# A change to a kernel

A Trainium2 kernel in raw Bass. Each change is traced through the code before it is run; then its result is given, and at the end why.

## The inputs

From the reference program:

~~~python
kernel_name = 'mk_sandwich_d2_jaxref_r8_82e15a'
~~~

The reference program's inputs, by name, type and shape:

~~~text
L0_attn_x: float32 [4, 1024, 128]
L0_attn_Wq: float32 [128, 128]
L0_attn_Wk: float32 [128, 128]
L0_attn_Wv: float32 [128, 128]
L0_attn_Wo: float32 [128, 128]
L0_ffn_centroids: float32 [8, 128]
L0_ffn_ln_g: float32 [8, 128]
L0_ffn_ln_b: float32 [8, 128]
L0_ffn_w1: float32 [8, 512, 128]
L0_ffn_b1: float32 [8, 512]
L0_ffn_w2: float32 [8, 128, 512]
L0_ffn_b2: float32 [8, 128]
L1_attn_W_qkv: float32 [128, 384]
L1_attn_b_qkv: float32 [384]
L1_attn_W_proj: float32 [128, 128]
L1_attn_b_proj: float32 [128]
L1_ffn_ln_scale: float32 [128]
L1_ffn_ln_bias: float32 [128]
L1_ffn_attn_w: float32 [128, 128]
L1_ffn_attn_b: float32 [128]
L1_ffn_gate_w: float32 [8, 128]
L1_ffn_w1: float32 [8, 128, 512]
L1_ffn_b1: float32 [8, 512]
L1_ffn_w2: float32 [8, 512, 128]
L1_ffn_b2: float32 [8, 128]
L1_ffn_next_w: float32 [128, 128]
L1_ffn_next_b: float32 [128]
~~~

## The kernel

This version passes the check below. Parts that the changes do not touch are left out, as marked.

~~~python
# ... lines 1 to 5 stand in the diff
B, S = 4, 1024
TB = S // P
T = B * TB
H, HD = 16, 8
GH = 4
G = H // GH
E0, F0 = 8, 512
FC = F0 // P
EPS = 1e-5
STOP = 99
SCALE = HD ** -0.5
LOW = -3.0e38
F32 = mybir.dt.float32
BF16 = mybir.dt.bfloat16
I32 = mybir.dt.int32
U32 = mybir.dt.uint32
ALU = mybir.AluOpType
ACT = mybir.ActivationFunctionType
AX = mybir.AxisListType
class Scope:
    def __init__(self, nc, ctx, phase=""):
        self.nc, self.ctx, self.phase = nc, ctx, phase
    def sb(self, name, shape, dt=F32):
        return self.ctx.enter_context(self.nc.sbuf_tensor(self.phase + name, shape, dt))
    def ps(self, name, shape, dt=F32):
        return self.ctx.enter_context(self.nc.psum_tensor(self.phase + name, shape, dt))
    def sem(self, name):
        return self.ctx.enter_context(self.nc.semaphore(self.phase + name))
def project_heads(nc, io, keep):
    X, ident, Q4, K4, Vg = keep["X"], keep["ident"], keep["Q4"], keep["K4"], keep["Vg"]
    tri = keep["tri"]
    with ExitStack() as ctx:
        m = Scope(nc, ctx, "p1_")
        W = m.sb("l0_w", [P, 5, D])
# ... lines 40 to 51 left out
        bank = [m.ps(f"proj{i}", [P, S]) for i in range(4)]
        s_x, s_w = m.sem("x_loaded"), m.sem("w_loaded")
# ... lines 54 to 63 left out
        apart = keep["apart"]
        block = ctx.enter_context(nc.Block())
        @block.sync
        def _(sp):
            sp.dma_start(X[:, :, :], io["x"].rearrange("b (t p) d -> p (b t) d", p=P)).then_inc(s_x, 16)
# ... lines 69 to 79 left out
        def _(pool):
            pool.memset(ident[:, :], 0.0).then_inc(s_ident, 1)
# ... lines 82 to 84 left out
            pool.memset(tri[:, :], 0.0).then_inc(s_z, 1)
# ... lines 86 to 89 left out
            pool.memset(Q4[64:P, :, :, :].bitcast(F32), 0.0).then_inc(s_z, 1)
            pool.memset(K4[64:P, :, :, :].bitcast(F32), 0.0).then_inc(s_z, 1)
            pool.wait_ge(s_z, 4)
            pool.memset(K4[96:99, :, :, :], 1.0).then_inc(s_z, 1)
            pool.wait_ge(s_z, 5)
            with pool.Fori(0, B) as b:
                for w in range(2):
# ... lines 97 to 102 left out
                    pool.sem_inc(apart["pool"], 1)
# ... lines 104 to 106 left out
        def _(dve):
# ... lines 108 to 110 left out
            dve.wait_ge(s_x, 16)
            dve.wait_ge(s_w, 32)
            with dve.Fori(0, B) as b:
                for t in range(TB):
                    dve.bn_stats(stats[:, t, :], X[:, bass.ds(b * TB + t, 1), :].rearrange("p a d -> p (a d)")).then_inc(s_stat, 1)
                dve.wait_ge(s_stat, TB * b + TB + 2)
                dve.sem_inc(apart["dve"], 1)
# ... lines 118 to 120 left out
                dve.tensor_scalar(var[:, :], mv[:, :, 1], EPS, None, ALU.add).then_inc(s_var, 1)
# ... lines 122 to 124 left out
                for t in range(TB):
                    dve.tensor_scalar(xn[:, t, :], X[:, bass.ds(b * TB + t, 1), :].rearrange("p a d -> p (a d)"),
                                      mv[:, t, 0:1], rstd[:, t:t + 1], ALU.subtract, ALU.mult).then_inc(s_xn, 1)
                for w in range(2):
                    dve.wait_ge(s_proj, 4 * b + 2 * w + 1)
                    dve.tensor_tensor(part_c[:, w, :], bank[(1, 3)[w]][:, :], rope[:, 0, :], ALU.mult).then_inc(s_c, 1)
                    dve.wait_ge(s_proj, 4 * b + 2 * w + 2)
                    dve.tensor_tensor(part_s[:, w, :], bank[(2, 0)[w]][:, :], rope[:, 1, :], ALU.mult).then_inc(s_s, 1)
                    dve.wait_ge(s_s, 2 * b + w + 1)
                    dve.wait_ge(s_c, 2 * b + w + 1)
                    dve.tensor_tensor(rot[:, w, :], part_c[:, w, :], part_s[:, w, :], ALU.add).then_inc(s_rot, 1)
                dve.wait_ge(s_r1, 2 * b + 2)
        @block.scalar
        def _(act):
            with act.Fori(0, B) as b:
# ... lines 140 to 142 left out
                act.activation(xnT[:, :], bank[0][:, :], ACT.Copy).then_inc(s_xnT, 1)
                for w in range(2):
                    act.wait_ge(s_rot, 2 * b + w + 1)
                    act.activation(split[:, w, 0, :], rot[:, w, :], ACT.Copy).then_inc(s_p1, 1)
                    act.wait_ge(s_r1, 2 * b + w + 1)
                    act.activation(split[:, w, 1, :], rest[:, w, 0, :], ACT.Copy).then_inc(s_p2, 1)
                act.wait_ge(s_v, b + 1)
                for g in range(G):
                    act.activation(Vg[:, bass.ds(b * G + g, 1), :, :].rearrange("p a t r -> p (a t) r"),
                                   bank[1][:, :].rearrange("p (t g r) -> p t g r", t=TB, g=G)[:, :, g, :],
                                   ACT.Copy).then_inc(s_vout, 1)
# ... lines 154 to 156 left out
        def _(pe):
# ... lines 158 to 160 left out
            with pe.Fori(0, B) as b:
                pe.wait_ge(s_xn, TB * b + TB)
                for t in range(TB):
                    tr = pe.transpose(bank[0][:, t * P:(t + 1) * P], xn[:, t, :], ident[:, :])
                tr.then_inc(s_tr, 1)
                pe.wait_ge(s_xnT, b + 1)
                for j, k in ((0, 1), (1, 2), (2, 3), (3, 0)):
                    for c in range(2):
                        mm = pe.matmul(bank[k][:, c * 512:(c + 1) * 512], W[:, j, :], xnT[:, c * 512:(c + 1) * 512],
                                       start=True, stop=True)
                    mm.then_inc(s_proj, 1)
                pe.wait_ge(s_c, 2 * b + 1)
                for t in range(TB):
                    mm = pe.matmul(bank[1][:, t * P:(t + 1) * P], xnT[:, t * P:(t + 1) * P], W[:, 4, :],
                                   start=True, stop=True)
                mm.then_inc(s_v, 1)
                pe.wait_ge(s_vout, G * b + G)
# ... lines 178 to 188 stand in the diff
    q0 = max(c * 512, kb * P)
    return q0, (c + 1) * 512 - q0
def causal_attention(nc, io, keep):
    ident, Q4, K4, Vg, Vone, tri = (keep[k] for k in ("ident", "Q4", "K4", "Vg", "Vone", "tri"))
    NB = G * NS
    with ExitStack() as ctx:
        m = Scope(nc, ctx, "p2_")
        PT = m.sb("probs", [P, 3, GH, 512])
        rowmax = m.sb("rowmax", [P, 2, GH, TB])
        half_max = m.sb("half_max", [P, 2, GH, 4])
        negmax = m.sb("negmax", [GH * TB, P])
        max_rest = m.sb("max_rest", [GH * TB, 2, P])
# ... lines 201 to 209 stand in the diff
        s_pv = m.sem("pv_done")
        s_sq, s_max = m.sem("score_rows_ready"), m.sem("maxima_done")
        s_mt, s_neg = m.sem("maxima_transposed"), m.sem("maxima_negated")
        s_sp = m.sem("maxima_split_steps")
        s_row = m.sem("maxima_rows_stored")
        s_v = m.sem("v_group_ready")
        s_o = m.sem("o_evacuated")
        s_oout = [m.sem(f"o_stored{c}") for c in range(2)]
        apart = keep["apart"]
# ... lines 219 to 223 left out
        def load(sp, b, g):
            n = b * G + g
            for i in range(3):
                for j in range(3):
                    r = 24 * i + 8 * j
                    for dst, src, part in ((Q4, io["q_parts"], i), (K4, io["k_parts"], j)):
                        rows = src.rearrange("i b (g h d) s -> i d (b g) h s", g=G, h=GH)[part, :, bass.ds(n, 1), :, :]
# ... lines 231 to 233 left out
        def _(sp):
# ... lines 235 to 238 left out
            def max_rows(n, buf):
                sp.wait_ge(s_sp, 5 * n + 10)
                for i in range(3):
                    sp.dma_start(Q4[96 + i:97 + i, buf, :, :].rearrange("a h (t q) -> a (h t) q", q=P),
# ... lines 243 to 248 left out
            def body(b, last):
                for g in range(G):
# ... lines 251 to 253 left out
                    if not last:
                        sp.wait_ge(s_st, 2 * NS * (b * G + g + 1))
                        load(sp, b + 1, g)
                    store_o(b, g, 1)
            batches(sp, body)
            for c in range(2):
# ... lines 260 to 266 stand in the diff
                q0, w = span(s)
                if s == 0:
                    pe.wait_ge(s_row, 48 * (b * G + g + 1))
# ... lines 270 to 275 stand in the diff
                    mm.then_inc(s_st, 1)
                return [lambda: tile(0), lambda: tile(1)]
            def maxima(b, i):
                g, ms = i // NS % G, i % NS
                b = b + i // NB
                h = ms // 3
                if ms == 0:
                    pe.wait_ge(s_ops[g], OPS * (b + 1))
                def tile(j):
# ... lines 285 to 297 stand in the diff
                c, kb = STEPS[s]
                q0, w = span(s)
                n = b * G + g
                if s == 0:
                    pe.wait_ge(s_v, n + 1)
                if kb == 0:
                    pe.wait_ge(s_o, 2 * n + c + 1)
                if kb >= 4 * c:
                    pe.wait_ge(s_diag, TB * n + kb + 1)
                else:
                    pe.wait_ge(s_exp, 2 * (n * NS + s) + 4)
                for j in range(GH):
                    mm = pe.matmul(o_ps[32 * j:32 * j + 32, q0 - c * 512:512], Vone[:, g % 2, kb, j, :],
                                   PT[:, s % 3, j, 0:w], start=(kb == 0), stop=(kb == 4 * c + 3))
                mm.then_inc(s_pv, 1)
# ... lines 313 to 333 stand in the diff
            def maxima(b, i):
                g, ms = i // NS % G, i % NS
                b = b + i // NB
                h = ms // 3
                n0 = 4 * ((b * G + g) * NS + ms)
                if ms == 0:
# ... lines 340 to 357 stand in the diff
            def body(b, last):
                for i in range(NB):
                    if not (last and i + MAX_LEAD >= NB):
                        maxima(b, i + MAX_LEAD)
            batches(dve, body)
        @block.scalar
        def _(act):
            def exps(b, i):
                s = i % NS
                _, w = span(s)
                n = (b * G) * NS + i
                act.wait_ge(s_pv, n + 1)
                for hp in range(2):
                    act.wait_ge(s_st, 2 * n + hp + 1)
                    act.activation(PT[:, s % 3, 2 * hp:2 * hp + 2, 0:w], st[hp][:, :, 0:w], ACT.Exp,
                                   scale=SCALE).then_inc(s_exp, 1)
# ... lines 374 to 380 stand in the diff
            negate(0)
            for i in range(ST_LEAD):
                exps(0, i)
# ... lines 384 to 393 stand in the diff
                        act.wait_ge(s_pv, b * NB + i + 4)
                        act.wait_ge(s_oout[c], 16 * n + 16)
                        act.activation(o_sb[:, c, :], o_ps[:, :], ACT.Copy).then_inc(s_o, 1)
            batches(act, body)
        @block.gpsimd
        def _(pool):
            def v_group(n, par):
                pool.wait_ge(s_pv, NS * n - NS + 3)
                pool.sem_inc(apart["pool"], 1)
                pool.tensor_copy(Vone[:, par, :, :, 0:HD],
                                 Vg[:, bass.ds(n, 1), :, :].rearrange("p a t (h d) -> p (a t) h d", h=GH)).then_inc(s_v, 1)
                pool.wait_ge(s_v, n + 1)
            def split_max(n, first=False):
                pool.wait_ge(s_neg, n + 2)
                if not first:
                    pool.wait_ge(s_row, 48 * n)
                src = negmax[:, :]
                for i in range(3):
                    pool.sem_inc(apart["pool"], 1)
# ... lines 413 to 418 left out
            def mask(b, i):
                s = i % NS
# ... lines 421 to 423 left out
                pool.wait_ge(s_exp, 2 * (b * NB + i) + 4)
                pool.sem_inc(apart["pool"], 1)
                part = PT[:, s % 3, :, 0:P]
                pool.affine_select(out=part, in_=part, compare_op=ALU.is_ge, fill=0.0, base=0,
                                   pattern=[[0, GH], [1, P]], channel_multiplier=-1).then_inc(s_diag, 1)
                pool.wait_ge(s_diag, TB * G * b + TB * (i // NS) + kb + 1)
            pool.sem_inc(s_pv, 3)
            pool.sem_inc(s_sp, 5)
            pool.tensor_copy(Vone[:, 0, :, :, 0:HD], Vg[:, 0, :, :].rearrange("p t (h d) -> p t h d", h=GH)).then_inc(s_v, 1)
# ... lines 433 to 447 left out
RING = 4
MAXTILES = -(-(T + E0 - 1) // RING) * RING
def merge_heads(nc, io, keep):
    X, ident, XN, XH = keep["X"], keep["ident"], keep["XN"], keep["XH"]
    with ExitStack() as ctx:
        m = Scope(nc, ctx, "p3_")
        Wo = m.sb("wo", [P, D])
        C = m.sb("centroids", [P, E0])
# ... lines 456 to 466 left out
        t_ps = m.ps("t_ps", [P, S])
# ... lines 468 to 470 left out
        s_rc, s_attT, s_y = m.sem("sums_inverted"), m.sem("attT_ready"), m.sem("y_ready")
        s_st = m.sem("ln_steps")
        s_in, s_rt = m.sem("inverse_variance_ready"), m.sem("rstd_ready")
        s_yn, s_x = m.sem("y_normed"), m.sem("x_updated")
# ... lines 475 to 477 left out
        apart = keep["apart"]
# ... lines 479 to 491 left out
        def _(dve):
            dve.wait_ge(s_att, 16 * 2 * B * H)
            with dve.Fori(0, B) as b:
                dve.reciprocal(recip[:, :], sums[:, bass.ds(b, 1), :].rearrange("p a s -> p (a s)")).then_inc(s_rc, 1)
                dve.wait_ge(s_rc, b + 1)
                dve.tensor_tensor(attT[:, :], att[:, bass.ds(b, 1), :].rearrange("p a s -> p (a s)"), recip[:, :],
                                  ALU.mult).then_inc(s_attT, 1)
# ... lines 499 to 564 left out
        def _(pe):
            pe.wait_ge(s_w, 32)
            with pe.Fori(0, B) as b:
                pe.wait_ge(s_attT, b + 1)
                for t in range(TB):
                    mm = pe.matmul(y_ps[:, t, :], attT[:, t * P:(t + 1) * P], Wo[:, :], start=True, stop=True)
                mm.then_inc(s_y, 1)
                pe.wait_ge(s_xn, TB * b + TB)
                for t in range(TB):
                    mm = pe.transpose(t_ps[:, t * P:(t + 1) * P], xn[:, t, :], ident[:, :])
                mm.then_inc(s_tr, 1)
                pe.wait_ge(s_xnT, b + 1)
                for t in range(TB):
                    mm = pe.matmul(a_ps[:, t, :], xnT[:, t * P:(t + 1) * P], C[:, :], start=True, stop=True)
                mm.then_inc(s_a, 1)
def route(nc, io, keep):
    XH, aff, pos, gate, tile_expert = keep["XH"], keep["aff"], keep["pos"], keep["gate"], keep["tile_expert"]
    NE = T * E0
    with ExitStack() as ctx:
        m = Scope(nc, ctx, "p4_")
        top = m.sb("top", [P, T])
# ... lines 586 to 591 left out
        before = m.sb("before", [P, P], BF16)
# ... lines 593 to 599 left out
        first = m.sb("first", [P, E0])
        last = m.sb("last", [P, E0])
# ... lines 602 to 701 left out
def experts(nc, io, keep):
    ident, tile_expert = keep["ident"], keep["tile_expert"]
    with ExitStack() as ctx:
# ... lines 705 to 724 left out
        s_y = m.sem("y_ready")
        s_yo = m.sem("y_kept")
        s_out = [m.sem(f"y_stored{r}") for r in range(RING)]
        apart = keep["apart"]
# ... lines 729 to 768 left out
        def _(pe):
            def transpose(k, r):
                i = k * RING + r
                pe.wait_ge(s_ld[r % RING], 16 * (k + 1 + r // RING))
                pe.wait_ge(s_in, i + 1)
                pe.transpose(x_ps[r % 2][:, :], xs[:, r % RING, :], ident[:, :]).then_inc(s_tr, 1)
            def hidden(k, r):
# ... lines 776 to 779 left out
                for c in range(FC):
                    mm = pe.matmul(h_ps[r % 2][:, c, :], w1[:, r % RING, c * P:(c + 1) * P], xin[:, r % RING, :],
                                   start=True, stop=True)
                mm.then_inc(s_h, 1)
            def output(k, r):
# ... lines 785 to 788 left out
                for c in range(FC):
                    mm = pe.matmul(y_ps[r % 2][:, :], hT[:, r, c, :], W2[:, bass.ds(e, 1), c, :].rearrange("p a d -> p (a d)"),
# ... lines 791 to 805 left out
        def _(act):
            act.sem_inc(s_r, 2 * FC)
            act.wait_ge(s_w, 64)
            def body(k, last):
                for r in range(RING):
# ... lines 811 to 815 left out
                    for c in range(FC):
                        act.activation(hT[:, r, c, :], h_ps[r % 2][:, c, :], ACT.Relu,
                                       bias=small[:, bass.ds(e, 1), 2 + c]).then_inc(s_r, 1)
            rounds(act, body)
        @block.vector
        def _(dve):
            def scale(k, r):
# ... lines 823 to 846 left out
def normalise(dve, s_step, base, apart, rows, stats, mv, var, inv, s_in):
# ... lines 848 to 850 left out
    dve.sem_inc(apart, 1)
# ... lines 852 to 854 left out
    dve.tensor_scalar(var, mv[:, :, 1], EPS, None, ALU.add).then_inc(s_step, 1)
# ... lines 856 to 859 left out
def combine_and_project(nc, io, keep):
    X, XN, ident, gate, pos = (keep[k] for k in ("X", "XN", "ident", "gate", "pos"))
    qT, kT, VP = keep["qT"], keep["kT"], keep["VP"]
    with ExitStack() as ctx:
        m = Scope(nc, ctx, "p6_")
        W = m.sb("w", [P, 4, D])
        bias = m.sb("bias", [P, 3])
# ... lines 867 to 871 left out
        t_ps = m.ps("t_ps", [P, S])
# ... lines 873 to 875 left out
        s_zn, s_x, s_xn = m.sem("z_normed"), m.sem("x_updated"), m.sem("xn_ready")
        s_tr, s_xnT = m.sem("xn_transposed"), m.sem("xnT_ready")
        s_p, s_pe, s_vp, s_vpe = m.sem("projected"), m.sem("projections_kept"), m.sem("vp_ready"), m.sem("vp_kept")
        apart = keep["apart"]
        block = ctx.enter_context(nc.Block())
        @block.sync
        def _(sp):
            sp.dma_start(W[:, :, :], io["l1_w"]).then_inc(s_w, 16)
            sp.dma_start(bias[:, :], io["b_qkv"]).then_inc(s_w, 16)
# ... lines 885 to 890 left out
        def _(dve):
            dve.wait_ge(s_g, 16 * T)
            with dve.Fori(0, B) as b:
                for t in range(TB):
                    dve.scalar_tensor_tensor(out=z[:, t, :], in0=row_tile(back, b, t),
                                             scalar=gate[:, bass.ds(b * TB + t, 1)], in1=row_tile(XN, b, t),
                                             op0=ALU.mult, op1=ALU.add).then_inc(s_z, 1)
                dve.wait_ge(s_z, TB * b + TB)
                dve.sem_inc(apart["dve"], 1)
# ... lines 900 to 902 left out
                for t in range(TB):
                    dve.tensor_scalar(zn[:, t, :], z[:, t, :], mv[:, 0, t, 0:1], rstd[:, 0, t:t + 1],
                                      ALU.subtract, ALU.mult).then_inc(s_zn, 1)
                dve.wait_ge(s_zn, TB * b + TB)
                rows = X[:, bass.ds(b * TB, TB), :]
                dve.tensor_tensor(rows, rows, zn[:, :, :], ALU.add).then_inc(s_x, 1)
                dve.wait_ge(s_x, b + 1)
                dve.sem_inc(apart["dve"], 1)
# ... lines 911 to 913 left out
                for t in range(TB):
                    dve.tensor_scalar(xn[:, t, :], row_tile(X, b, t), mv[:, 1, t, 0:1], rstd[:, 1, t:t + 1],
                                      ALU.subtract, ALU.mult).then_inc(s_xn, 1)
                dve.wait_ge(s_tr, b + 1)
        @block.scalar
        def _(act):
            act.wait_ge(s_w, 32)
            with act.Fori(0, B) as b:
# ... lines 922 to 925 left out
                act.activation(xnT[:, :], t_ps[:, :], ACT.Copy).then_inc(s_xnT, 1)
                for j, dst in ((2, vT[:, :]), (0, qT[:, bass.ds(b * S, S)]), (1, kT[:, bass.ds(b * S, S)])):
                    act.wait_ge(s_p, 3 * b + {2: 1, 0: 2, 1: 3}[j])
                    act.sem_inc(apart["act"], 1)
                    act.activation(dst, p_ps[j][:, :], ACT.Identity, bias=bias[:, j:j + 1]).then_inc(s_pe, 1)
                act.wait_ge(s_vp, b + 1)
                act.sem_inc(apart["act"], 1)
                act.activation(VP[:, bass.ds(b * TB, TB), :], t_ps[:, :].rearrange("p (t d) -> p t d", t=TB),
                               ACT.Copy).then_inc(s_vpe, 1)
        @block.tensor
        def _(pe):
            pe.wait_ge(s_w, 32)
            with pe.Fori(0, B) as b:
                pe.wait_ge(s_xn, TB * b + TB)
                for t in range(TB):
                    mm = pe.transpose(t_ps[:, t * P:(t + 1) * P], xn[:, t, :], ident[:, :])
                mm.then_inc(s_tr, 1)
                pe.wait_ge(s_xnT, b + 1)
                for j in (2, 0, 1):
                    for c in range(2):
                        mm = pe.matmul(p_ps[j][:, c * 512:(c + 1) * 512], W[:, j, :], xnT[:, c * 512:(c + 1) * 512],
                                       start=True, stop=True)
                    mm.then_inc(s_p, 1)
                pe.wait_ge(s_pe, 3 * b + 1)
                for t in range(TB):
                    mm = pe.matmul(t_ps[:, t * P:(t + 1) * P], vT[:, t * P:(t + 1) * P], W[:, 3, :], start=True, stop=True)
# ... lines 952 to 959 stand in the diff
    with ExitStack() as ctx:
        m = Scope(nc, ctx, "p7_")
# ... lines 962 to 972 stand in the diff
        total = m.sb("total", [P, 4])
# ... lines 974 to 986 stand in the diff
        s_pt = m.sem("pT_ready")
        s_y = m.sem("pv_ready")
        s_i = m.sem("sums_inverted")
        s_o = m.sem("rows_out")
        apart = keep["apart"]
        block = ctx.enter_context(nc.Block())
# ... lines 993 to 996 left out
        def ahead(last, i):
            return not (last and i >= TB)
        @block.sync
        def _(sp):
# ... lines 1001 to 1007 left out
            def body(b, last):
                for i in range(TB):
                    if ahead(last, i + 4):
# ... lines 1011 to 1013 left out
        def _(pe):
            def scores(b, i):
                n = b * TB + i
                pe.wait_ge(s_q[i % 4], 16 * (b * (TB // 4) + i // 4 + 1))
                pe.wait_ge(s_x, n + 1)
                for c in range(2):
                    mm = pe.matmul(s_ps[i % 2][:, c * 512:(c + 1) * 512], q[:, i % 4, :],
                                   kT[:, bass.ds((b + i // TB) * S + c * 512, 512)], start=True, stop=True)
                mm.then_inc(s_s, 1)
# ... lines 1023 to 1036 stand in the diff
                                   VP[:, bass.ds((b + i // TB) * TB + k, 1), :].rearrange("p a d -> p (a d)"),
                                   start=(k == 0), stop=(k == TB - 1))
                mm.then_inc(s_y, 1)
            for i in range(QK_LEAD):
                scores(0, i)
            transpose(0, 0)
            pv(0, 0)
            def body(b, last):
                for i in range(TB):
                    if ahead(last, i + PV_LEAD):
                        transpose(b, i + PV_LEAD)
                    if ahead(last, i + QK_LEAD):
                        scores(b, i + QK_LEAD)
                    if ahead(last, i + PV_LEAD):
                        pv(b, i + PV_LEAD)
            batches(pe, body)
        @block.scalar
        def _(act):
# ... lines 1055 to 1139 stand in the diff
                dve.wait_ge(s_o, n + 3)
                dve.reciprocal(inv[:, i % 2:i % 2 + 1], total[:, i % 4:i % 4 + 1]).then_inc(s_i, 1)
                dve.wait_ge(s_i, n + 1)
# ... lines 1143 to 1163 stand in the diff
    X, Y, ident, XA = (keep[k] for k in ("X", "Y", "ident", "XA"))
    with ExitStack() as ctx:
        m = Scope(nc, ctx, "p8_")
        W = m.sb("attn_w", [P, D])
        vec = m.sb("vectors", [P, 3])
        zn, flat, xh = (m.sb(n, [P, TB, D]) for n in ("zn", "flat", "xh"))
        stats, mv = m.sb("stats", [P, 2, TB, 6]), m.sb("mv", [P, 2, TB, 2])
        var, inv, rstd = (m.sb(n, [P, 4, TB]) for n in ("var", "inv", "rstd"))
        hT, fT = m.sb("hT", [P, S]), m.sb("fT", [P, S])
        h_ps, f_ps, a_ps = (m.ps(n, [P, S]) for n in ("h_ps", "f_ps", "a_ps"))
        s_w = m.sem("w_loaded")
        s_st, s_in, s_rt, s_v2 = m.sem("ln_steps"), m.sem("inverse_variance_ready"), m.sem("rstd_ready"), m.sem("var2_steps")
        s_zn, s_x, s_f, s_h = m.sem("y_normed"), m.sem("x_updated"), m.sem("flat_ready"), m.sem("xh_ready")
        s_tr, s_T, s_a, s_xa = m.sem("transposed"), m.sem("transposes_kept"), m.sem("attn_ready"), m.sem("xa_ready")
        apart = keep["apart"]
# ... lines 1179 to 1184 left out
        def _(dve):
            with dve.Fori(0, B) as b:
                k = b * (4 * TB + 2)
                normalise(dve, s_st, k, apart["dve"], lambda t: row_tile(Y, b, t), stats[:, 0], mv[:, 0], var[:, 0, :], inv[:, 0, :], s_in)
                dve.wait_ge(s_rt, 3 * b + 1)
                for t in range(TB):
                    dve.tensor_scalar(zn[:, t, :], row_tile(Y, b, t), mv[:, 0, t, 0:1], rstd[:, 0, t:t + 1],
                                      ALU.subtract, ALU.mult).then_inc(s_zn, 1)
                dve.wait_ge(s_zn, TB * b + TB)
                rows = X[:, bass.ds(b * TB, TB), :]
                dve.tensor_tensor(rows, rows, zn[:, :, :], ALU.add).then_inc(s_x, 1)
                dve.wait_ge(s_x, b + 1)
                dve.sem_inc(apart["dve"], 1)
                normalise(dve, s_st, k + 2 * TB + 1, apart["dve"], lambda t: row_tile(X, b, t), stats[:, 1], mv[:, 1],
                          var[:, 1, :], inv[:, 1, :], s_in)
                dve.wait_ge(s_in, 3 * b + 2)
                dve.tensor_tensor(var[:, 2, :], mv[:, 1, :, 1], inv[:, 1, :], ALU.mult).then_inc(s_v2, 1)
                dve.wait_ge(s_v2, 2 * b + 1)
                dve.tensor_scalar(var[:, 3, :], var[:, 2, :], EPS, None, ALU.add).then_inc(s_v2, 1)
# ... lines 1204 to 1206 left out
                for t in range(TB):
                    dve.tensor_scalar(flat[:, t, :], row_tile(X, b, t), mv[:, 1, t, 0:1], rstd[:, 1, t:t + 1],
                                      ALU.subtract, ALU.mult).then_inc(s_f, 1)
                dve.wait_ge(s_f, TB * b + TB)
                for t in range(TB):
                    dve.tensor_scalar(xh[:, t, :], flat[:, t, :], rstd[:, 2, t:t + 1], None, ALU.mult).then_inc(s_h, 1)
                dve.wait_ge(s_a, b + 1)
                dve.wait_ge(s_T, 2 * b + 2)
                dve.tensor_tensor(XA[:, bass.ds(b * S, S)], a_ps[:, :], fT[:, :], ALU.add).then_inc(s_xa, 1)
                dve.wait_ge(s_xa, b + 1)
        @block.scalar
        def _(act):
            act.wait_ge(s_w, 32)
            with act.Fori(0, B) as b:
# ... lines 1221 to 1224 left out
                act.activation(fT[:, :], f_ps[:, :], ACT.Identity, bias=vec[:, 2:3]).then_inc(s_T, 1)
                act.wait_ge(s_tr, 2 * b + 2)
                act.activation(hT[:, :], h_ps[:, :], ACT.Identity, scale=vec[:, 0:1], bias=vec[:, 1:2]).then_inc(s_T, 1)
                act.wait_ge(s_xa, b + 1)
        @block.tensor
        def _(pe):
            pe.wait_ge(s_w, 32)
            with pe.Fori(0, B) as b:
                for ready, src, dst in ((s_f, flat, f_ps), (s_h, xh, h_ps)):
                    pe.wait_ge(ready, TB * b + TB)
                    for t in range(TB):
                        mm = pe.transpose(dst[:, t * P:(t + 1) * P], src[:, t, :], ident[:, :])
                    mm.then_inc(s_tr, 1)
                pe.wait_ge(s_T, 2 * b + 2)
                for c in range(2):
                    mm = pe.matmul(a_ps[:, c * 512:(c + 1) * 512], W[:, :], hT[:, c * 512:(c + 1) * 512], start=True, stop=True)
                mm.then_inc(s_a, 1)
                pe.wait_ge(s_xa, b + 1)
E1 = 8
CH = B * S // (2 * E1)
CT = CH // P
def static_experts(nc, io, keep):
    XA, Z = keep["XA"], keep["Z"]
    with ExitStack() as ctx:
# ... lines 1249 to 1268 left out
        apart = keep["apart"]
# ... lines 1270 to 1280 left out
        def _(pe):
            def first(k, i):
                n, e = k * E1 + i, i % E1
                pe.wait_ge(s_g, FC * n + FC)
                for c in range(FC):
                    mm = pe.matmul(h_ps[i % 2][:, c, :], W1[:, e, c * P:(c + 1) * P], XA[:, bass.ds(n * CH, CH)],
                                   start=True, stop=True)
                mm.then_inc(s_h, 1)
            def second(k, i):
# ... lines 1290 to 1292 left out
                for c in range(FC):
                    mm = pe.matmul(e_ps[i % 2][:, :], W2[:, e, c, :], hT[:, i % 2, c, :], start=(c == 0), stop=(c == FC - 1))
                mm.then_inc(s_eo, 1)
            def third(k, i):
# ... lines 1297 to 1299 left out
                for t in range(CT):
                    mm = pe.matmul(n_ps[i % 2][:, t, :], eoT[:, i % 2, t * P:(t + 1) * P], Wn[:, :], start=True, stop=True)
# ... lines 1302 to 1337 left out
        def _(dve):
            def expert_bias(k, i):
# ... lines 1340 to 1342 left out
                dve.tensor_scalar(eoT[:, i % 2, :], e_ps[i % 2][:, :], b12[:, e, FC:FC + 1], None, ALU.add).then_inc(s_ek, 1)
# ... lines 1344 to 1349 left out
            def body(k, last):
                for i in range(E1):
# ... lines 1352 to 1356 left out
                    dve.tensor_tensor(pre[:, i % 2, :, :], n_ps[i % 2][:, :, :],
                                      bn[:, :].unsqueeze(1).broadcast_to([P, CT, D]), ALU.add).then_inc(s_nb, 1)
            micro_batches(dve, body)
def finish_rows(nc, io, keep):
    X, Z = keep["X"], keep["Z"]
    with ExitStack() as ctx:
# ... lines 1363 to 1367 left out
        s_zn, s_x, s_out = m.sem("z_normed"), m.sem("x_updated"), m.sem("x_stored")
        apart = keep["apart"]["dve"]
        block = ctx.enter_context(nc.Block())
        @block.vector
        def _(dve):
            with dve.Fori(0, B) as b:
                normalise(dve, s_st, b * (2 * TB + 1), apart, lambda t: row_tile(Z, b, t), stats, mv, var[:, :], inv[:, :], s_in)
                dve.wait_ge(s_rt, b + 1)
                for t in range(TB):
                    dve.tensor_scalar(zn[:, t, :], row_tile(Z, b, t), mv[:, t, 0:1], rstd[:, t:t + 1],
                                      ALU.subtract, ALU.mult).then_inc(s_zn, 1)
                dve.wait_ge(s_zn, TB * b + TB)
                rows = X[:, bass.ds(b * TB, TB), :]
                dve.tensor_tensor(rows, rows, zn[:, :, :], ALU.add).then_inc(s_x, 1)
                dve.wait_ge(s_x, b + 1)
# ... lines 1383 to 1388 left out
        def _(sp):
            with sp.Fori(0, B) as b:
                sp.wait_ge(s_x, b + 1)
                sp.dma_start(io["out"][bass.ds(b, 1), :, :].rearrange("b (t p) d -> p (b t) d", p=P),
                             X[:, bass.ds(b * TB, TB), :]).then_inc(s_out, 16)
            sp.wait_ge(s_out, 16 * B)
def build(nc, io, stop):
    with ExitStack() as ctx:
        m = Scope(nc, ctx)
        apart = {e: m.sem(f"{e}_apart") for e in ("act", "dve", "pool")}
        keep = {"apart": apart, "X": m.sb("X", [P, T, D]), "ident": m.sb("ident", [P, P])}
        with ExitStack() as attn:
            a = Scope(nc, attn)
            keep["tri"] = a.sb("tri", [P, 4 * P])
            keep["Q4"] = a.sb("q_operands", [P, G, GH, S], BF16)
            keep["K4"] = a.sb("k_operands", [P, G, GH, S], BF16)
            keep["Vg"] = a.sb("v_groups", [P, B * G, TB, GH * HD])
            keep["Vone"] = a.sb("v_with_ones", [P, 2, TB, GH, 32])
            project_heads(nc, io, keep)
            causal_attention(nc, io, keep)
        if stop == 2:
            return store(nc, io, keep["X"])
# ... lines 1411 to 1413 left out
        with ExitStack() as moe:
# ... lines 1415 to 1419 left out
            if stop == 3:
                return store(nc, io, keep["X"])
# ... lines 1422 to 1424 left out
        if stop == 6:
            return store(nc, io, keep["X"])
# ... lines 1427 to 1430 left out
        if stop == 8:
            return store(nc, io, keep["X"])
# ... lines 1433 to 1435 left out
def store(nc, io, X):
    with ExitStack() as ctx:
        m = Scope(nc, ctx)
        s = m.sem("stored")
        block = ctx.enter_context(nc.Block())
        @block.sync
        def _(sp):
# ... lines 1443 to 1449 stand in the diff
    turned = [np.asarray(inputs[f"L0_attn_W{k}"]).T for k in "qkvo"]
    Wq, Wk, Wv, Wo = turned
    arrays = {
        "x": np.asarray(inputs["L0_attn_x"]),
        "l0_w": np.stack([Wq, Wq[:, swap], Wk, Wk[:, swap], Wv, Wo], axis=1),
    }
    A = {k: np.asarray(v) for k, v in inputs.items()}
# ... lines 1457 to 1460 left out
    arrays["small"] = np.concatenate([per_row(A["L0_ffn_ln_g"]), per_row(A["L0_ffn_ln_b"]), per_row(A["L0_ffn_b1"])], -1)
    arrays["b2"] = A["L0_ffn_b2"]
    qkv = A["L1_attn_W_qkv"]
    arrays["l1_w"] = np.stack([qkv[:, 0:D], qkv[:, D:2 * D], qkv[:, 2 * D:], A["L1_attn_W_proj"]], 1)
# ... lines 1465 to 1467 left out
    arrays["ffn_vectors"] = np.stack([A["L1_ffn_ln_scale"], A["L1_ffn_ln_bias"], A["L1_ffn_attn_b"]], 1)
    arrays["f_w1"] = A["L1_ffn_w1"].transpose(1, 0, 2)
    arrays["f_w2"] = A["L1_ffn_w2"].reshape(E1, FC, P, D).transpose(2, 0, 1, 3)
    arrays["f_b12"] = np.concatenate([per_row(A["L1_ffn_b1"]), per_row(A["L1_ffn_b2"])], -1)
    arrays["next_w"] = A["L1_ffn_next_w"].T
    arrays["next_b"] = A["L1_ffn_next_b"]
    freq = (1.0 / 10000.0 ** (np.arange(0, HD, 2, dtype=np.float32) / HD)).astype(np.float32)
    angle = np.outer(np.arange(S, dtype=np.float32), freq)
    angle = np.concatenate([angle, angle], -1).T
    sign = np.where(np.arange(HD) % 2 == 0, -1.0, 1.0).astype(np.float32)[:, None]
    arrays["rope"] = np.stack([np.tile(np.cos(angle), (H, 1)), np.tile(np.sin(angle) * sign, (H, 1))], 1).astype(np.float32)
    nc = bacc.Bacc("TRN2", target_bir_lowering=False, num_devices=1)
    io, feed = {}, {}
    for name, a in arrays.items():
        feed["in_" + name] = np.ascontiguousarray(a)
# ... lines 1483 to 1491 left out
~~~

## The check

Each version is built for the chip and then run in the instruction-level simulator with its race detector on. The run must end, and the outputs must be finite and agree with the reference within bounds. A version can fail by a data race, a semaphore race, a deadlock, NaN or inf, wrong values, a read of memory that it has not written, or a refusal by the build. The simulator fills memory that was never written with NaN and refuses most reads of bytes that still belong to an earlier tile. The race detector takes semaphore waits and drains, with what follows from them, as order. Queue order serves between TensorE's matmuls and transposes, except in the row-tile case below; on another engine it does not order a compute instruction's write after an earlier compute instruction's read, whatever the distance. It also counts as data races, when nothing orders them, two engines on one PSUM bank and 32-partition quadrant, reads included; two matmuls from different row tiles of one tiling mode into one bank and quadrant; and two Pool instructions in which different Q7 cores both read or both write the same 16 partitions, the cores being counted from each operand's start partition. A wait on an engine's compute instruction covers its earlier compute instructions. Most reads of SBUF or PSUM bytes last written under another tensor's name are refused, padding included.

## Change 1, to the kernel above

~~~diff
--- before.py
+++ after.py
@@ -1,5 +1,6 @@
 from contextlib import ExitStack
 import concourse.bass as bass
+import numpy as np
 from concourse import mybir
 P = 128
 D = 128
@@ -178,11 +179,11 @@
                 pe.wait_ge(s_s, 2 * b + 2)
 STEPS = [(0, kb) for kb in range(4)] + [(1, kb) for kb in range(8)]
 NS = len(STEPS)
-ST_LEAD, MAX_LEAD = 2, 21
+ST_LEAD, MAX_LEAD = 2, 23
 MAX_STEPS = [
-    [(0, 0, 128, "only"), (1, 0, 256, "only"), (2, 0, 384, "only"), (3, 0, 512, "only")],
-    [(4, 0, 512, "first"), (5, 0, 512, "first"), (4, 512, 128, "last"), (5, 512, 256, "last")],
-    [(6, 0, 512, "first"), (7, 0, 512, "first"), (6, 512, 384, "last"), (7, 512, 512, "last")],
+    [(6, 0, 512, "first"), (0, 0, 128, "only"), (7, 0, 512, "first"), (2, 0, 384, "only")],
+    [(4, 0, 512, "first"), (5, 0, 512, "first"), (1, 0, 256, "only"), (5, 512, 256, "last")],
+    [(3, 0, 512, "only"), (4, 512, 128, "last"), (7, 512, 512, "last"), (6, 512, 384, "last")],
 ]
 def span(step):
     c, kb = STEPS[step]
@@ -201,9 +202,9 @@
         max_parts = m.sb("max_parts", [GH * TB, 3, P], BF16)
         o_sb = m.sb("o_sb", [P, 2, 512])
         st = [m.ps(f"st{i}", [P, 2, 512]) for i in range(2)]
-        sq = [m.ps(f"sq{i}", [P, 512]) for i in range(2)]
+        sq = [m.ps(f"sq{i}", [P, 512]) for i in range(3)]
         o_ps = m.ps("o_ps", [P, 512])
-        mt = m.ps("mt", [P, 512])
+        mt = st[1][0:GH * TB, 1, 0:P]
         s_ops = [m.sem(f"operands_loaded{g}") for g in range(G)]
         s_st, s_exp = m.sem("scores_ready"), m.sem("exps_done")
         s_diag = m.sem("diagonal_masked")
@@ -260,7 +261,8 @@
                 sp.wait_ge(s_oout[c], 16 * (B * G + 1))
         @block.tensor
         def _(pe):
-            def scores(b, i):
+            def scores(b, i, last=False):
+                final = last and i // NS == G - 1
                 g, s = i // NS % G, i % NS
                 b = b + i // NB
                 c, kb = STEPS[s]
@@ -270,6 +272,8 @@
                 def tile(hp):
                     u = 2 * ((b * G + g) * NS + s) + hp
                     pe.wait_ge(s_exp, u + 1)
+                    if s == 4 and hp == 1 and not final:
+                        pe.wait_ge(s_neg, b * G + g + 3)
                     for h in (0, 1):
                         mm = pe.matmul(st[hp][:, h, 0:w], K4[:, g, 2 * hp + h, kb * P:(kb + 1) * P],
                                        Q4[:, g, 2 * hp + h, q0:q0 + w], start=True, stop=True)
@@ -285,13 +289,13 @@
                     qb, k0, w, _ = MAX_STEPS[ms % 3][j]
                     n = 4 * ((b * G + g) * NS + ms) + j
                     pe.wait_ge(s_max, n + 1)
-                    pe.matmul(sq[j % 2][:, 0:w], Q4[0:96, g, h, qb * P:(qb + 1) * P], K4[0:96, g, h, k0:k0 + w],
+                    pe.matmul(sq[(4 * ms + j) % 3][:, 0:w], Q4[0:96, g, h, qb * P:(qb + 1) * P], K4[0:96, g, h, k0:k0 + w],
                               start=True, stop=True).then_inc(s_sq, 1)
                 return [lambda j=j: tile(j) for j in range(4)]
             def transpose_max(n, par):
-                pe.wait_ge(s_max, 4 * NS * (n + 1) + 2)
+                pe.wait_ge(s_max, 4 * NS * (n + 1) + 3)
                 pe.wait_ge(s_neg, n + 1)
-                pe.matmul(mt[0:GH * TB, 0:P], rowmax[:, par, :, :].rearrange("p h t -> p (h t)"), ident[:, :],
+                pe.matmul(mt, rowmax[:, par, :, :].rearrange("p h t -> p (h t)"), ident[:, :],
                           is_transpose=True, start=True, stop=True).then_inc(s_mt, 1)
             def pv(b, i):
                 g, s = i // NS, i % NS
@@ -313,21 +317,20 @@
             for i in range(MAX_LEAD):
                 for t in maxima(0, i):
                     t()
-                if i == NS + 1:
+                if i == NS - 1:
                     transpose_max(0, 0)
             for i in range(ST_LEAD):
                 for t in scores(0, i):
                     t()
             def body(b, last):
                 for i in range(NB):
-                    sc = scores(b, i + ST_LEAD) if not (last and i + ST_LEAD >= NB) else []
+                    sc = scores(b, i + ST_LEAD, last) if not (last and i + ST_LEAD >= NB) else []
                     mx = maxima(b, i + MAX_LEAD) if not (last and i + MAX_LEAD >= NB) else []
-                    for k in range(2):
-                        for t in sc[k:k + 1] + mx[2 * k:2 * k + 2]:
-                            t()
-                    if i % NS == 4 and not (last and i // NS == G - 1):
+                    if i % NS == 4 - ST_LEAD and not (last and i // NS == G - 1):
+                        pe.wait_ge(s_exp, 2 * (b * NB + i + ST_LEAD) + 2)
                         transpose_max(b * G + i // NS + 1, (i // NS + 1) % 2)
-                    pv(b, i)
+                    for t in sc[0:1] + mx[0:1] + sc[1:2] + mx[1:3] + [lambda: pv(b, i)] + mx[3:4]:
+                        t()
             batches(pe, body)
         @block.vector
         def _(dve):
@@ -340,18 +343,19 @@
                     dve.wait_ge(s_mt, b * G + g + 1)
                 for j, (qb, k0, w, how) in enumerate(MAX_STEPS[ms % 3]):
                     dve.wait_ge(s_sq, n0 + j + 1)
+                    bank = sq[(4 * ms + j) % 3]
                     out = rowmax[:, g % 2, h, qb:qb + 1]
                     part = half_max[:, g % 2, h, qb - 4:qb - 3] if qb >= 4 else None
                     if how == "first":
-                        dve.tensor_reduce(part, sq[j % 2][:, 0:w], AX.X, ALU.max).then_inc(s_max, 1)
+                        dve.tensor_reduce(part, bank[:, 0:w], AX.X, ALU.max).then_inc(s_max, 1)
                         continue
                     if how == "last":
-                        dve.wait_ge(s_max, n0 + j + 1)
+                        dve.wait_ge(s_max, n0 + j + 3)
                     dve.sem_inc(apart["dve"], 1)
-                    dve.tensor_tensor_reduce(out=sq[j % 2][:, 0:w], in0=sq[j % 2][:, 0:w], in1=tri[:, 512 - w:512], scale=1.0,
+                    dve.tensor_tensor_reduce(out=bank[:, 0:w], in0=bank[:, 0:w], in1=tri[:, 512 - w:512], scale=1.0,
                                              scalar=(LOW if how == "only" else part), op0=ALU.add, op1=ALU.max,
                                              accum_out=out).then_inc(s_max, 1)
-            dve.sem_inc(s_max, 2)
+            dve.sem_inc(s_max, 3)
             dve.sem_inc(s_mt, 2)
             for i in range(MAX_LEAD):
                 maxima(0, i)
@@ -374,7 +378,7 @@
             def negate(n):
                 act.wait_ge(s_mt, n + 3)
                 act.wait_ge(s_sp, 5 * n + 5)
-                act.activation(negmax[:, :], mt[0:GH * TB, 0:P], ACT.Copy, scale=-1.0).then_inc(s_neg, 1)
+                act.activation(negmax[:, :], mt, ACT.Copy, scale=-1.0).then_inc(s_neg, 1)
             act.sem_inc(s_exp, 2)
             act.sem_inc(s_o, 1)
             act.sem_inc(s_neg, 1)
@@ -384,10 +388,10 @@
             def body(b, last):
                 for i in range(NB):
                     g, s = i // NS, i % NS
+                    if s == 4 - ST_LEAD and not (last and g == G - 1):
+                        negate(b * G + g + 1)
                     if not (last and i + ST_LEAD >= NB):
                         exps(b, i + ST_LEAD)
-                    if s == 4 and not (last and g == G - 1):
-                        negate(b * G + g + 1)
                     if s in (3, NS - 1):
                         c = int(s > 3)
                         n = b * G + g
@@ -952,8 +956,11 @@
                 mm.then_inc(s_vp, 1)
                 pe.wait_ge(s_vpe, b + 1)
                 pe.wait_ge(s_pe, 3 * b + 3)
-BAND = {p: float(__import__("math").log(p / (1 - p))) for p in (0.95, 0.85, 0.25, 0.1)}
-QK_LEAD, F_LEAD, EXP_LEAD, PV_LEAD = 4, 3, 2, 1
+UNIT = 0.2
+BAND = {p: float(np.log(p / (1 - p))) for p in (0.95, 0.85, 0.25, 0.1)}
+TERMS = ((0.1, ALU.is_ge, ALU.add, 0.5), (0.85, ALU.is_gt, ALU.mult, 2.5),
+         (0.25, ALU.is_ge, ALU.mult, 3.5), (0.95, ALU.is_gt, ALU.mult, 2.5))
+QK_LEAD, TERM_LEAD, F_LEAD, EXP_LEAD, PV_LEAD = 5, 4, 3, 2, 1
 assert TB % 4 == 0
 def banded_attention(nc, io, keep):
     ident, qT, kT, VP, Y = (keep[k] for k in ("ident", "qT", "kT", "VP", "Y"))
@@ -962,11 +969,9 @@
         bp = m.sb("b_proj", [P, D])
         q = m.sb("q", [P, 4, P])
         x = m.sb("x", [P, 4, S])
-        low_d, low_c, low = (m.sb(n, [P, S]) for n in ("low_d", "low_c", "low_sum"))
-        lows = m.sb("lows", [P, 2, S])
-        up_a = m.sb("up_a", [P, S], BF16)
-        up = m.sb("up", [P, S], BF16)
-        factor = m.sb("factor", [P, S])
+        terms = m.sb("band_terms", [P, 2, 4, S], BF16)
+        pairs = m.sb("term_pairs", [P, 2, 2, S], BF16)
+        factor = m.sb("factor", [P, S], BF16)
         f = m.sb("f", [P, 2, S])
         top, neg = m.sb("top", [P, 2]), m.sb("neg", [P, 2])
         probs = m.sb("probs", [P, 2, S])
@@ -974,13 +979,14 @@
         inv = m.sb("inv", [P, 2])
         pT = m.sb("pT", [P, 2, TB, P])
         s_ps = [m.ps(f"s_ps{r}", [P, S]) for r in range(2)]
-        t_ps = [m.ps(f"t_ps{r}", [P, 4, P]) for r in range(2)]
+        t_ps = m.ps("t_ps", [P, TB, P])
         y_ps = [m.ps(f"y_ps{r}", [P, D]) for r in range(2)]
         s_b = m.sem("b_loaded")
         s_q = [m.sem(f"q_loaded{r}") for r in range(4)]
         s_s = m.sem("scores_ready")
         s_x = m.sem("scores_scaled")
-        s_low = m.sem("low_steps")
+        s_term = m.sem("band_terms_ready")
+        s_pair = m.sem("term_pairs_ready")
         s_f = m.sem("band_steps")
         s_e = m.sem("exps_ready")
         s_t = m.sem("p_transposed")
@@ -1023,14 +1029,13 @@
             def transpose(b, i):
                 n = b * TB + i
                 pe.wait_ge(s_e, n + 3)
-                for c in range(2):
-                    pe.wait_ge(s_pt, 2 * n + c + 1)
-                    for k in range(4):
-                        mm = pe.transpose(t_ps[c][:, k, :], probs[:, i % 2, (4 * c + k) * P:(4 * c + k + 1) * P], ident[:, :])
-                    mm.then_inc(s_t, 1)
+                pe.wait_ge(s_pt, n + 1)
+                for k in range(TB):
+                    mm = pe.transpose(t_ps[:, k, :], probs[:, i % 2, k * P:(k + 1) * P], ident[:, :])
+                mm.then_inc(s_t, 1)
             def pv(b, i):
                 n = b * TB + i
-                pe.wait_ge(s_pt, 2 * n + 4)
+                pe.wait_ge(s_pt, n + 2)
                 pe.wait_ge(s_o, n + 3)
                 for k in range(TB):
                     mm = pe.matmul(y_ps[i % 2][:, :], pT[:, i % 2, k, :],
@@ -1055,85 +1060,74 @@
             def scale(b, i):
                 n = b * TB + i
                 act.wait_ge(s_s, n + 5)
-                act.wait_ge(s_f, 5 * n + 5)
+                act.wait_ge(s_f, 3 * n + 3)
                 act.activation(x[:, i % 4, :], s_ps[i % 2][:, :], ACT.Copy, scale=SCALE).then_inc(s_x, 1)
             def exps(b, i):
                 n = b * TB + i
-                act.wait_ge(s_f, 5 * (n + 5))
-                act.wait_ge(s_t, 2 * n + 2)
+                act.wait_ge(s_f, 3 * (n + 5))
+                act.wait_ge(s_t, n + 1)
                 act.wait_ge(s_o, n + 1)
-                act.activation(probs[:, i % 2, :], f[:, i % 2, :], ACT.Exp, bias=neg[:, i % 2:i % 2 + 1],
+                act.activation(probs[:, i % 2, :], f[:, i % 2, :], ACT.Exp, bias=neg[:, i % 2:i % 2 + 1], scale=UNIT,
                                accum_out=total[:, i % 4:i % 4 + 1]).then_inc(s_e, 1)
             def keep_t(b, i):
                 n = b * TB + i
-                act.wait_ge(s_t, 2 * n + 6)
+                act.wait_ge(s_t, n + 3)
                 act.wait_ge(s_y, n + 1)
-                act.wait_ge(s_pt, 2 * n + 3)
-                act.activation(pT[:, i % 2, 4:8, :], t_ps[1][:, :, :], ACT.Copy).then_inc(s_pt, 1)
+                act.activation(pT[:, i % 2, :, :], t_ps[:, :, :], ACT.Copy).then_inc(s_pt, 1)
             act.sem_inc(s_x, 2)
             act.sem_inc(s_e, 2)
             for i in range(QK_LEAD):
                 scale(0, i)
-            for i in range(EXP_LEAD):
-                exps(0, i)
+            exps(0, 0)
             keep_t(0, 0)
+            exps(0, 1)
             def body(b, last):
                 for i in range(TB):
+                    if ahead(last, i + PV_LEAD):
+                        keep_t(b, i + PV_LEAD)
+                    if ahead(last, i + EXP_LEAD):
+                        exps(b, i + EXP_LEAD)
                     if ahead(last, i + QK_LEAD):
                         scale(b, i + QK_LEAD)
-                    if ahead(last, i + EXP_LEAD):
-                        exps(b, i + EXP_LEAD)
-                    if ahead(last, i + PV_LEAD):
-                        keep_t(b, i + PV_LEAD)
             batches(act, body)
         @block.gpsimd
         def _(pool):
-            def lows_of(b, i):
+            def pair_terms(b, i):
                 n = b * TB + i
-                pool.wait_ge(s_x, n + 3)
-                pool.sem_inc(apart["pool"], 1)
-                pool.tensor_scalar(low_d[:, :], x[:, i % 4, :], BAND[0.1], -0.2, ALU.is_lt, ALU.mult).then_inc(s_low, 1)
-                pool.wait_ge(s_low, 3 * n + 1)
-                pool.sem_inc(apart["pool"], 1)
-                pool.tensor_scalar(low_c[:, :], x[:, i % 4, :], BAND[0.25], -0.7, ALU.is_lt, ALU.mult).then_inc(s_low, 1)
-                pool.wait_ge(s_low, 3 * n + 2)
-                pool.wait_ge(s_f, 5 * (n + 3))
-                pool.tensor_tensor(lows[:, i % 2, :], low_d[:, :], low_c[:, :], ALU.add).then_inc(s_low, 1)
-                pool.wait_ge(s_low, 3 * n + 3)
-            for i in range(QK_LEAD):
-                lows_of(0, i)
+                pool.wait_ge(s_term, 4 * n + 4)
+                pool.wait_ge(s_f, 3 * (n + 3))
+                pool.tensor_tensor(pairs[:, i % 2, :, :], terms[:, i % 2, 0:2, :], terms[:, i % 2, 2:4, :],
+                                   ALU.add).then_inc(s_pair, 1)
+                pool.wait_ge(s_pair, n + 3)
+            pool.sem_inc(s_pair, 2)
+            for i in range(TERM_LEAD):
+                pair_terms(0, i)
             def body(b, last):
                 for i in range(TB):
-                    if ahead(last, i + QK_LEAD):
-                        lows_of(b, i + QK_LEAD)
+                    if ahead(last, i + TERM_LEAD):
+                        pair_terms(b, i + TERM_LEAD)
             batches(pool, body)
         @block.vector
         def _(dve):
+            def band_terms(b, i):
+                n = b * TB + i
+                dve.wait_ge(s_x, n + 3)
+                dve.wait_ge(s_pair, n + 1)
+                for k, (p, compare, op, value) in enumerate(TERMS):
+                    dve.tensor_scalar(terms[:, i % 2, k, :], x[:, i % 4, :], BAND[p], value, compare, op).then_inc(s_term, 1)
             def band(b, i):
                 n = b * TB + i
-                dve.wait_ge(s_x, n + 3)
-                k = 5 * n + 20
-                dve.tensor_scalar(up_a[:, :], x[:, i % 4, :], BAND[0.85], 2.0, ALU.is_gt, ALU.add).then_inc(s_f, 1)
+                dve.wait_ge(s_pair, n + 3)
+                k = 3 * n + 12
+                dve.wait_ge(s_f, k)
+                dve.tensor_tensor(factor[:, :], pairs[:, i % 2, 0, :], pairs[:, i % 2, 1, :], ALU.add).then_inc(s_f, 1)
                 dve.wait_ge(s_f, k + 1)
-                dve.scalar_tensor_tensor(out=up[:, :], in0=x[:, i % 4, :], scalar=BAND[0.95], in1=up_a[:, :],
-                                         op0=ALU.is_gt, op1=ALU.add).then_inc(s_f, 1)
-                dve.wait_ge(s_f, k + 2)
-                dve.wait_ge(s_low, 3 * n + 3)
-                dve.scalar_tensor_tensor(out=factor[:, :], in0=up[:, :], scalar=0.5, in1=lows[:, i % 2, :],
-                                         op0=ALU.mult, op1=ALU.add).then_inc(s_f, 1)
-                dve.wait_ge(s_f, k + 3)
                 dve.wait_ge(s_e, n + 1)
                 dve.sem_inc(apart["dve"], 1)
                 dve.tensor_tensor_reduce(out=f[:, i % 2, :], in0=factor[:, :], in1=x[:, i % 4, :], scale=1.0, scalar=LOW,
                                          op0=ALU.mult, op1=ALU.max, accum_out=top[:, i % 2:i % 2 + 1]).then_inc(s_f, 1)
-                dve.wait_ge(s_f, k + 4)
-                dve.tensor_scalar(neg[:, i % 2:i % 2 + 1], top[:, i % 2:i % 2 + 1], -1.0, None, ALU.mult).then_inc(s_f, 1)
-            def keep_t(b, i):
-                n = b * TB + i
-                dve.wait_ge(s_t, 2 * n + 5)
-                dve.wait_ge(s_y, n + 1)
-                dve.wait_ge(s_pt, 2 * n + 2)
-                dve.tensor_copy(pT[:, i % 2, 0:4, :], t_ps[0][:, :, :]).then_inc(s_pt, 1)
+                dve.wait_ge(s_f, k + 2)
+                dve.tensor_scalar(neg[:, i % 2:i % 2 + 1], top[:, i % 2:i % 2 + 1], -UNIT, None, ALU.mult).then_inc(s_f, 1)
             def finish(b, i):
                 n = b * TB + i
                 dve.wait_ge(s_y, n + 3)
@@ -1143,21 +1137,22 @@
                 dve.scalar_tensor_tensor(out=row_tile(Y, b, i), in0=y_ps[i % 2][:, :], scalar=inv[:, i % 2:i % 2 + 1],
                                          in1=bp[:, :], op0=ALU.mult, op1=ALU.add).then_inc(s_o, 1)
             dve.sem_inc(s_s, 4)
-            dve.sem_inc(s_f, 20)
-            dve.sem_inc(s_t, 4)
-            dve.sem_inc(s_pt, 2)
+            dve.sem_inc(s_f, 12)
+            dve.sem_inc(s_t, 2)
+            dve.sem_inc(s_pt, 1)
             dve.sem_inc(s_y, 2)
             dve.sem_inc(s_o, 4)
             dve.wait_ge(s_b, 16)
+            band_terms(0, 0)
             for i in range(F_LEAD):
+                band_terms(0, i + 1)
                 band(0, i)
-            keep_t(0, 0)
             def body(b, last):
                 for i in range(TB):
+                    if ahead(last, i + TERM_LEAD):
+                        band_terms(b, i + TERM_LEAD)
                     if ahead(last, i + F_LEAD):
                         band(b, i + F_LEAD)
-                    if ahead(last, i + PV_LEAD):
-                        keep_t(b, i + PV_LEAD)
                     finish(b, i)
             batches(dve, body)
 def ffn_inputs(nc, io, keep):
@@ -1443,7 +1438,6 @@
             sp.dma_start(io["out"].rearrange("b (t p) d -> p (b t) d", p=P), X[:, :, :]).then_inc(s, 16)
             sp.wait_ge(s, 16)
 def kernel(**inputs):
-    import numpy as np
     import concourse.bacc as bacc
     from concourse.bass_utils import run_bass_kernel_spmd
     swap = np.arange(D) ^ 1
~~~

### Trace

1. Hunks in order.
 - numpy becomes a module import.
 - `MAX_LEAD` goes 21 to 23, and `MAX_STEPS` is reordered.
 - `sq` grows to three banks, and `mt` becomes `st[1][0:GH * TB, 1, 0:P]`.
 - `scores` gains an `s_neg` wait, and maxima tiles rotate through `% 3`.
 - `transpose_max` moves and takes an `s_exp` wait. The `s_max` seed becomes 3, and `negate` moves to s = 2.
 - Phase 7 gets `TERMS`, bf16 `terms`/`pairs`/`factor`, one `t_ps`, `QK_LEAD` 5 and a new Pool `pair_terms`. All `keep_t` work goes to ScalarE, and the counts are rescaled.

2. PSUM room. Phase 2: `st` 2x2 banks, `sq` 3, `o_ps` 1, total 8. Before it was 4+2+1+1. Phase 7: `s_ps` 4 banks, `t_ps` [P,8,128] fp32 is 4 KiB or 2 banks, as the two one-bank tiles were; `y_ps` unchanged. Each transpose is 512 bytes at a multiple of 512, so none crosses a bank. Phase 7 SBUF: terms 16 KiB + pairs 8 + factor 2 = 26, replacing 28. Both fit.

3. Does `MAX_STEPS` still cover every query block? 0, 1, 2, 3 appear once as "only" with widths 128, 256, 384, 512. Blocks 4 to 7 each have a "first" of 512 and a "last" of 128, 256, 384, 512. The tightest pair is (5 first) at row 1 j=1 and (5 last) at j=3. `dve.wait_ge(s_max, n0 + j + 3)` with seed 3 means all n0+j earlier reductions are complete, so every `part` is ready.

4. Bank rotation in `sq`. There are 48 tiles per group and 48 % 3 = 0, so the bank is global n % 3. PE waits `s_max >= n+1`; with seed 3 that is n-2 completions, so tiles 0..n-3 are finished, including the bank's last user. DVE waits `s_sq >= n0+j+1`. PE and DVE never meet in one bank. For `half_max` and `rowmax` reuse two groups later, `s_mt >= n+1` with seed 2 means transpose n-2 is done, and that transpose waited on all that group's reductions.

5. `mt` now shares a bank with scores. Prelude: `transpose_max(0, 0)` at i = 11 waits `s_max >= 51`, which is 48 tiles. The scores(0,0) hp=1 tile overwrites that bank. Is negate(0) finished? scores s=0 waits `s_row >= 48`; `max_rows(0)` waits `s_sp >= 10`, and `split_max` waits `s_neg >= 2`, i.e. negate(0). It is ordered.

6. `mt` in the body, trip i=2 of group 0. The scores issued are steps 0..3. `pe.wait_ge(s_exp, 2 * (b * NB + i + ST_LEAD) + 2)` is 10; with seed 2, eight exps are complete, which is steps 0..3 in both halves. So `st[1]` has no live reader. Transpose 1 needs maxima 12..23. The prelude issued 0..22 and trip 0 issued 23, so `s_max >= 99` can be reached. Then scores step 4 hp=1 waits `s_neg >= n+3` = 3: seed 1 plus negates 0 and 1. Overwriting is ordered after the read.

7. Can that block? ScalarE at s=2 does negate(1) before exps(4), and exps(3) went out the trip before. exps(3) needs pv 0 and step 3's score tiles, already issued. negate(1) waits `s_sp >= 10`, split 0, which scores(0,0) already required. The old order, exps(4) before the negate, is gone, so the `s_neg` wait has no cycle. Middle trip i=14: wait 2*16+2 = 34, steps 0..15 done; same shape. Last batch, group 3: transpose and negate are both skipped, and `final` uses (i+2)//12 = 3, so the wait is skipped too. For i = 46, 47 of a non-last batch the score step is 0 or 1, not 4. At i=38 of such a batch the transpose is for b*4+4, parity 0, matching `g % 2`.

8. Lead of 23 against reloads. Maxima 48 is issued at i=25 and needs `load(b+1, 0)`, which waits on group 0's scores, issued by i=9. DVE group 3 maxima (36, at i=13) need transpose 1, issued at i=2. The printed SP work needs only earlier trips. Lines 251 to 253 and Pool's loop body at 433 to 447 are not printed.

9. Numbers in phase 7. Old factor: 1 + 0.5a + 0.5b - 0.2[x<B.1] - 0.7[x<B.25]. Divided by 0.2: 5 + 2.5a + 2.5b - lt1 - 3.5 lt2 = 0.5 + ge1 + 3.5 ge2 + 2.5a + 2.5b. `TERMS` gives exactly this. All are multiples of 0.5 up to 10, exact in bf16. `neg` is -UNIT*top and exp has `scale=UNIT`; the Trainium skill's ScalarE page gives func(scale*in+bias), so softmax is unchanged.

10. DVE and Pool order.
 - `band_terms(n)` waits `s_pair >= n+1`, seed 2: pair n-2 is done, so its `terms` slot is free. The `s_x >= n+3` wait means scale n is done.
 - Pool waits `s_term >= 4n+4` and `s_f >= 3n+9`, seed 12: band n-2 has released `pairs`.
 - `band` waits k = 3n+12 before rewriting `factor`, then k+1 and k+2 for its reads. `s_e >= n+1` frees `f` and `neg` (exps n-2).
 - scale waits `s_f >= 3n+3`, band n-4. That also covers the DVE's earlier `band_terms` reads of the same x slot.

11. ScalarE and PE. `transpose(n)` waits `s_pt >= n+1`, seed 1: keep n-1 is done, so the single `t_ps` is free. pv waits n+2: keep n. keep_t waits `s_t >= n+3`, seed 2, and `s_y >= n+1`: pv n-2 has left the pT slot. exps waits `s_t >= n+1`: transpose n-2. Seeds: transpose 0 cannot run before DVE's `s_pt` seed, which follows the `s_t` seed, and exps(0) needs band 0 after both. No wait can be met by the wrong increment.

12. Does the prelude run? scores 0..4: number 4 needs scale 2 and q slot 0 reloaded (the SP wait is not printed). scale(4) needs band 0, which needs terms 0 and pair 0. exps(0) follows, transpose 0, keep_t(0), then exps(1) after band 1. band(2) needs exps(0) and pair 2, which needs band 0. Trip 0: band_terms(4) needs scale 4; band(3) needs exps 1; ScalarE's exps(2) needs band 2; scale(5) needs score 5 and band 1. Each comes from the trip before or the prelude. Last trip, i=7: every ahead call is dropped and finish(31) waits `s_y >= 34`, which is 32 pv plus 2.

13. Operands. Pool's `tensor_tensor` reads and writes SBUF only, all 128 partitions, each core its own 16. All DVE operands start at partition 0. The reduce takes bf16 `in0` beside fp32 `in1`; the old `scalar_tensor_tensor` ran with that mix, and the Trainium skill states no ban. All new bytes are written before their first read.

14. No fault found. The riskiest access is the transpose into `st[1]`'s second bank. The `s_exp` wait before it and `pe.wait_ge(s_neg, b * G + g + 3)` after it close that. What remains is the unprinted SP and Pool lines. The forecast is a pass.

Verdict before the run: it passes the check (chance of passing: 85 in 100).

### Result

The version passed the check.

## Why change 1 passed

A near version failed with a data race:

~~~text
PsumBankConflict: PSUM bank conflict (core 0): PE WRITE(p2_st1) and the earlier Activation READ(p2_st1) both use PSUM bank 3, partitions 0-31, and nothing orders them: the earlier instruction is Activation instruction #49 and engine PE is only synchronized with Activation instructions through #47.
Prior Instruction I-5690 : ACT Activation wait:S[p2_scores_ready]>=R[Activation_tmp_5687] out=[dt.float32@p2_probs_set+1024:[[6144, 128], [512, 2], [1, 128]]] in=[dt.float32@p2_st1_set:[[1024, 128], [512, 2], [1, 128]], 0, 0.3535533905932738, 0] func=ActivationFunctionType.Exp  update:S[p2_exps_done]++1
[cut]
~~~

From that version to this one:

~~~diff
--- before.py
+++ after.py
@@ -14,5 +14,5 @@
 FC = F0 // P
 EPS = 1e-5
-STOP = 2
+STOP = 99
 SCALE = HD ** -0.5
 LOW = -3.0e38
@@ -205,5 +205,5 @@
         sq = [m.ps(f"sq{i}", [P, 512]) for i in range(3)]
         o_ps = m.ps("o_ps", [P, 512])
-        mt = st[1][0:GH * TB, 1, P:2 * P]
+        mt = st[1][0:GH * TB, 1, 0:P]
         s_ops = [m.sem(f"operands_loaded{g}") for g in range(G)]
         s_st, s_exp = m.sem("scores_ready"), m.sem("exps_done")
@@ -327,8 +327,9 @@
                     sc = scores(b, i + ST_LEAD, last) if not (last and i + ST_LEAD >= NB) else []
                     mx = maxima(b, i + MAX_LEAD) if not (last and i + MAX_LEAD >= NB) else []
+                    if i % NS == 4 - ST_LEAD and not (last and i // NS == G - 1):
+                        pe.wait_ge(s_exp, 2 * (b * NB + i + ST_LEAD) + 2)
+                        transpose_max(b * G + i // NS + 1, (i // NS + 1) % 2)
                     for t in sc[0:1] + mx[0:1] + sc[1:2] + mx[1:3] + [lambda: pv(b, i)] + mx[3:4]:
                         t()
-                    if i % NS == 3 - ST_LEAD and not (last and i // NS == G - 1):
-                        transpose_max(b * G + i // NS + 1, (i // NS + 1) % 2)
             batches(pe, body)
         @block.vector
@@ -388,8 +389,8 @@
                 for i in range(NB):
                     g, s = i // NS, i % NS
+                    if s == 4 - ST_LEAD and not (last and g == G - 1):
+                        negate(b * G + g + 1)
                     if not (last and i + ST_LEAD >= NB):
                         exps(b, i + ST_LEAD)
-                    if s == 3 - ST_LEAD and not (last and g == G - 1):
-                        negate(b * G + g + 1)
                     if s in (3, NS - 1):
                         c = int(s > 3)
~~~

The delicate place is `mt = st[1][0:GH * TB, 1, 0:P]`: the maxima transpose now writes a PSUM bank that ScalarE reads as scores. `pe.wait_ge(s_exp, 2 * (b * NB + i + ST_LEAD) + 2)` keeps it safe. At i=2 the value is 10; the seed is 2, so eight exps are finished, both halves of steps 0 to 3, exactly the steps issued.

The near version had no such wait. It issued the transpose at `i % NS == 3 - ST_LEAD`, trip 1, after step 3's score tiles. Its message names an Exp that reads `p2_st1` 128 columns wide and writes `probs` at +1024. That is slot 0, second half, which with this width fits step 3 only.

Its `mt` lay in columns P:2P, which that Exp does not read, so no byte was shared; the bank was. The rule is in the check and the message, and the Trainium skill's PSUM page agrees: a different address in the same bank and quadrant still collides. The column change alone would therefore not have cured it. Afterwards, `pe.wait_ge(s_neg, b * G + g + 3)` holds step 4's second tile until ScalarE has read `mt`, and `negate` ahead of `exps` in the trip keeps that wait free of a cycle.

The trace in hindsight. Step 6 decided it: its counts, 10 less the seed of 2 and 99 for transpose 1, recount correctly, and the near run shows the hazard it closes. Step 7 rightly closes the cycle.

Step 12 is false in "Each comes from the trip before or the prelude": score 5, which scale(5) needs, is issued by PE in trip 0 itself, since the prelude stops at score 4. No cycle follows, because score 5 needs only scale 3 and the second load of q slot 1 (its SP wait is not printed), and stands behind transpose 1, which needs exps 1.

Steps 8 and 12 rested partly on left-out SP and Pool lines. The pass settles those doubts for the checker, as it does step 13's bf16 operand beside an fp32 one. Chip behaviour: not run.

To carry over. When a PSUM tile is folded into a bank and quadrant that another engine reads, check that the new write waits for every issued read of that bank and quadrant, even of other columns, and that their next writer waits for the folded tile's reader.
